# A change to a kernel

A Trainium2 kernel in raw Bass. Each change is traced through the code before it is run; then its result is given, and at the end why.

## The inputs

From the reference program:

~~~python
kernel_name = 'mk_conv_attn_hybrid_d2_conv_nhwc96_1a7204'
~~~

The reference program's inputs, by name, type and shape:

~~~text
x: float32 [16, 64, 64, 96]
L0_conv_W1: float32 [384, 96]
L0_conv_b1: float32 [384]
L0_conv_W2: float32 [96, 384]
L0_conv_b2: float32 [96]
L0_conv_coef: float32 [384, 3]
L1_attn_w1: float32 [192, 96]
L1_attn_bn1_gamma: float32 [192]
L1_attn_bn1_beta: float32 [192]
L1_attn_bn1_mean: float32 [192]
L1_attn_bn1_var: float32 [192]
L1_attn_r: float32 [192, 192]
L1_attn_i: float32 [192, 192]
L1_attn_rb: float32 [192]
L1_attn_ib: float32 [192]
L1_attn_w2: float32 [96, 192]
L1_attn_bn2_gamma: float32 [96]
L1_attn_bn2_beta: float32 [96]
L1_attn_bn2_mean: float32 [96]
L1_attn_bn2_var: float32 [96]
L1_ffn_W1: float32 [384, 96]
L1_ffn_b1: float32 [384]
L1_ffn_W2: float32 [96, 384]
L1_ffn_b2: float32 [96]
~~~

## The kernel

This version passes the check below. Parts that the changes do not touch are left out, as marked.

~~~python
import numpy as np
import concourse.bass as bass
from concourse import mybir
from contextlib import ExitStack
F32 = mybir.dt.float32
F16 = mybir.dt.float16
F8 = mybir.dt.float8e5
ALU = mybir.AluOpType
ACT = mybir.ActivationFunctionType
AX = mybir.AxisListType
IMAGES, SIDE, C = 16, 64, 96
PAIRS = IMAGES // 2
# ... lines 13 to 17 left out
HM = HID0 // 128
CH = 192
BINS = SIDE // 2 + 1
QUAD_H, QUAD_W = 97, 98
BLK = 5
EPS_GN, EPS_LN, EPS_BN = 1e-5, 1e-5, 1e-5
def resample_matrices():
    k = np.arange(-SIDE // 2, SIDE // 2 + 1)
    def up(n):
        at = np.arange(n)[None, :, None] / n - np.arange(SIDE)[:, None, None] / SIDE
        return np.cos(2 * np.pi * k * at).sum(-1) / SIDE
    def down(n):
        weight = np.where(np.abs(k) == SIDE // 2, 0.5, 1.0)
        at = np.arange(SIDE)[None, :, None] / SIDE - np.arange(n)[:, None, None] / n
# ... lines 32 to 37 left out
def fourier_matrices():
    at = np.arange(SIDE)
# ... lines 40 to 46 left out
    fwd = np.zeros((128, BINS, 128))
    back = np.zeros((128, BINS, 128))
    for k1 in range(BINS):
        angle = 2 * np.pi * ((at[:, None] * (k1 + SIDE * at[None, :])) % TOKENS) / TOKENS
        cos, sin = np.cos(angle), np.sin(angle)
        fwd[:, k1, :] = np.block([[cos, -sin], [sin, cos]])
        weight = (0.5 if k1 in (0, SIDE // 2) else 1.0) / SIDE
        back[:, k1, :] = np.block([[cos.T, sin.T], [-sin.T, cos.T]]) * weight
    both = lambda m: np.block([[m, np.zeros_like(m)], [np.zeros_like(m), m]])
    return {"row_fwd": both(row_fwd), "row_back": both(row_back), "col_fwd": fwd, "col_back": back}
# ... lines 57 to 63 left out
def blocks_of(total, size):
    return [(at, min(size, total - at)) for at in range(0, total, size)]
class Steps:
    def __init__(self, sem, base=0):
        self.sem, self.base, self.n = sem, base, 0
    def mark(self, ins):
        ins.then_inc(self.sem, 1)
        self.n += 1
        return self.base + self.n
def conv_layer(nc, x, w, k, t1, inv1, inv2):
    cblocks = blocks_of(C, BLK)
    hblocks = blocks_of(QUAD_H, BLK)
    dblocks = blocks_of(C, 512 // SIDE)
    NA, NB, ND = len(cblocks), len(hblocks), len(dblocks)
# ... lines 78 to 81 left out
    with ctx:
        sb = lambda name, shape, dt=F32: ctx.enter_context(nc.sbuf_tensor("c_" + name, shape, dt))
        pb = lambda name, shape: ctx.enter_context(nc.psum_tensor("c_" + name, shape, F32))
        sem = lambda name: nc.alloc_semaphore("c_" + name)
# ... lines 86 to 92 left out
        w2 = sb("w2", [128, HM, C])
# ... lines 94 to 118 left out
        px = pb("px", [128, 2, 512])
# ... lines 120 to 137 left out
        x_full, x_free = sem("x_full"), sem("x_free")
# ... lines 139 to 141 left out
        PRE = [(up_h, k["up_h"]), (up_w, k["up_w"]), (down_w, k["down_w"]), (down_h, k["down_h"]),
               (row_mean, k["row_mean"]), (image_mean, k["image_mean"]),
               (w1[0:C, :], w["L0_conv_W1_t"]), (w1[C:C + 1, :], w["L0_conv_b1"].rearrange("(o n) -> o n", o=1)),
               (w2, w["L0_conv_W2_t"].rearrange("(m p) c -> p m c", p=128)),
# ... lines 146 to 153 left out
        def _(sp):
            for tile, source in PRE:
                sp.dma_start(full(tile), source).then_inc(loaded, 16)
            with sp.Fori(0, PAIRS) as p:
# ... lines 158 to 162 left out
            sp.wait_ge(t1_stored, 16 * PAIRS + 16)
        @block.gpsimd
        def _(pool):
# ... lines 166 to 169 left out
            pool.sem_inc(t1_stored, 16)
            pool.sem_inc(xl_free, 2)
            pool.wait_ge(ones_set, 3)
            with pool.Fori(0, PAIRS) as p:
# ... lines 174 to 179 left out
            for n, inv in enumerate((inv1, inv2)):
# ... lines 181 to 184 left out
        def _(pe):
# ... lines 186 to 188 left out
            for m in range(HM):
                nc.tensor.matmul(pg[0:QUAD_W, 0:C], c0[:, m, :], w2[:, m, :], start=(m == 0), stop=False)
            nc.tensor.matmul(pg[0:QUAD_W, 0:C], ones[:, :], b2[:, :], start=False, stop=True).then_inc(const_done, 1)
            pe.wait_ge(const_set, 1)
            with pe.Fori(0, PAIRS) as p:
# ... lines 194 to 204 left out
                for c_at, n in cblocks:
                    bank = fill_x()
                    pe.sem_inc(bank_taken, 1)
                    for i in range(n):
                        for b in range(2):
                            half = slice(SIDE * b, SIDE * b + SIDE)
                            last = nc.tensor.matmul(px[half, bank, QUAD_H * i:QUAD_H * (i + 1)],
                                                    xlv[half, c_at + i, :], up_h[half, :], start=True, stop=True)
                    last.then_inc(x_full, 1)
# ... lines 214 to 220 left out
                for b in range(2):
                    half = slice(SIDE * b, SIDE * b + SIDE)
                    def columns_up(i):
                        at, n = hblocks[i]
                        bank = fill_x()
                        if b == 0 and i == 0:
                            pe.wait_ge(x_free, XFILLS * p + NA + 2)
                        for r in range(n):
                            last = nc.tensor.matmul(px[0:C, bank, QUAD_W * r:QUAD_W * (r + 1)],
                                                    y1[half, :, at + r], up_w[half, :], start=True, stop=True)
                        last.then_inc(x_full, 1)
# ... lines 232 to 238 left out
                    def narrow(i):
                        n = hblocks[i][1]
                        bank = fill_v()
                        pe.wait_ge(h_free, 2 * NB * HM * p + HM * (NB * b + i) + 2 * HM)
                        for r in range(n):
                            for m in range(HM):
                                last = nc.tensor.matmul(pv[0:QUAD_W, bank, C * r:C * (r + 1)],
                                                        s[:, i % 2, m, QUAD_W * r:QUAD_W * (r + 1)], w2[:, m, :],
                                                        start=(m == 0), stop=(m == HM - 1))
                        last.then_inc(v_full, 1)
                    columns_up(0)
                    for i in range(NB):
# ... lines 251 to 253 left out
                        if i:
                            narrow(i - 1)
                    narrow(NB - 1)
                    def columns_down(j):
                        at, n = dblocks[j]
                        bank = fill_x()
                        if j == 0:
                            pe.wait_ge(v_free, VFILLS * p + b * (NB + ND) + NB + 2)
                        for i in range(n):
                            last = nc.tensor.matmul(px[0:QUAD_H, bank, SIDE * i:SIDE * (i + 1)], v[:, :, at + i],
                                                    down_w[:, :], start=True, stop=True)
                        last.then_inc(x_full, 1)
                    def rows_down(j):
                        at, n = dblocks[j]
                        bank = fill_v()
                        pe.wait_ge(x_free, XFILLS * p + NA + b * (NB + ND) + NB + j + 3)
                        nc.tensor.matmul(pv[half, bank, 0:n * SIDE], down_h[:, :], z[:, at:at + n, :],
# ... lines 271 to 277 left out
        def _(act):
            act.wait_ge(loaded, 16 * len(PRE))
            act.sem_inc(x_free, 2)
            with act.Fori(0, PAIRS) as p:
                for j, (at, n) in enumerate(cblocks):
                    act.wait_ge(x_full, XFILLS * p + j + 1)
                    ins = nc.scalar.activation(y1[:, at:at + n, :], px[:, j % 2, 0:n * QUAD_H], ACT.Copy)
                    ins.then_inc(x_free, 1)
                    if j == NA - 1:
                        act.sem_inc(xl_free, 1)
                act.wait_ge(gn, GN_STEPS * p + GN_STEPS)
                for b in range(2):
                    first = NA + b * (NB + ND)
                    def normalise(i):
                        n = hblocks[i][1] * QUAD_W
                        act.wait_ge(x_full, XFILLS * p + first + i + 1)
                        nc.scalar.activation(xu[0:C, i % 2, 0:n], px[0:C, (first + i) % 2, 0:n], ACT.Identity,
                                             bias=shift[:, b:b + 1], scale=rstd[:, b:b + 1]).then_inc(x_free, 1)
                    normalise(0)
                    for i in range(NB):
# ... lines 298 to 300 left out
                        for m in range(HM):
                            act.wait_ge(h_full, 2 * NB * HM * p + HM * (NB * b + i) + m + 1)
                            nc.scalar.activation(lin[:, m, 0:n], ph[:, m, 0:n], ACT.Identity,
                                                 bias=coef[:, m, 1:2], scale=coef[:, m, 2:3]).then_inc(lin_ready, 1)
                    for j, (at, n) in enumerate(dblocks):
                        act.wait_ge(x_full, XFILLS * p + first + NB + j + 1)
                        nc.scalar.activation(z[:, at:at + n, :], px[0:QUAD_H, (first + NB + j) % 2, 0:n * SIDE],
                                             ACT.Copy).then_inc(x_free, 1)
        @block.vector
        def _(dve):
            dve.wait_ge(loaded, 16 * len(PRE))
            dve.sem_inc(h_free, HM)
            dve.sem_inc(v_free, 2)
            for inv in (inv1, inv2):
                nc.vector.tensor_scalar(inv[:, :], inv[:, :], EPS_BN, None, ALU.add).then_inc(bn_var, 1)
# ... lines 316 to 319 left out
            with dve.Fori(0, PAIRS) as p:
# ... lines 321 to 326 left out
                dve.sem_inc(xl_free, 1)
                at = step.mark(nc.vector.tensor_reduce(
                    mean[:, :], pg[:, 0:2 * GROUPS].rearrange("p (g o) -> p g o", o=2), AX.X, ALU.add))
                dve.wait_ge(gn, at)
                at = step.mark(nc.vector.tensor_tensor(
                    dev[:, :, :], st[:, :, :, 1], mean[:, :].unsqueeze(2).to_broadcast([128, GROUPS, 2]), ALU.subtract))
                dve.wait_ge(gn, at)
                at = step.mark(nc.vector.tensor_tensor(dev2[:, :, :], dev[:, :, :], dev[:, :, :], ALU.mult))
                dve.wait_ge(gn, at)
                at = step.mark(nc.vector.scalar_tensor_tensor(
                    sp_var[:, :, :], st[:, :, :, 2], 1.0 / (SIDE * GCH / 2), dev2[:, :, :], ALU.mult, ALU.add))
                dve.wait_ge(gn, at)
                at = step.mark(nc.vector.tensor_reduce(sum_var[:, :], sp_var[:, :, :], AX.X, ALU.add))
# ... lines 340 to 345 left out
                step.mark(nc.vector.tensor_scalar(var_eps[:, :], pg[0:C, 66:68], 0.5, EPS_GN, ALU.mult, ALU.add))
                dve.wait_ge(gn_pow, p + 1)
                step.mark(nc.vector.scalar_tensor_tensor(
                    shift[:, :], pg[0:C, 64:66], -1.0, rstd[:, :], ALU.mult, ALU.mult))
                assert step.n == GN_STEPS
                for b in range(2):
                    first = b * (NB + ND)
                    def polynomial(i):
                        n = hblocks[i][1] * QUAD_W
                        for m in range(HM):
                            dve.wait_ge(lin_ready, 2 * NB * HM * p + HM * (NB * b + i) + m + 1)
                            nc.vector.tensor_tensor(s[:, i % 2, m, 0:n], lin[:, m, 0:n], ph[:, m, 0:n],
                                                    ALU.mult).then_inc(h_free, 1)
                    def keep_narrow(i):
                        at, n = hblocks[i]
                        dve.wait_ge(v_full, VFILLS * p + first + i + 1)
                        nc.vector.tensor_tensor(
                            v[:, at:at + n, :],
                            pv[0:QUAD_W, (first + i) % 2, 0:n * C].rearrange("p (r c) -> p r c", c=C),
                            const_v[:, :].unsqueeze(1).to_broadcast([QUAD_W, n, C]), ALU.add).then_inc(v_free, 1)
                    for i in range(NB):
                        polynomial(i)
                        if i:
                            keep_narrow(i - 1)
                    keep_narrow(NB - 1)
# ... lines 371 to 374 left out
                    for j, (at, n) in enumerate(dblocks):
                        dve.wait_ge(v_full, VFILLS * p + first + NB + j + 1)
                        ins = nc.vector.tensor_tensor(
                            resv[:, at:at + n, :], resv[:, at:at + n, :],
                            pv[half, (first + NB + j) % 2, 0:n * SIDE].rearrange("p (c w) -> p c w", w=SIDE), ALU.add)
                        ins.then_inc(v_free, 1)
                        if j == ND - 1:
                            dve.wait_ge(v_free, VFILLS * p + first + NB + ND + 2)
                            dve.sem_inc(res_ready, 1)
LN_W = 8
TR_W = 4
# ... lines 386 to 388 left out
class LayerNorm:
# ... lines 390 to 410 left out
    def centre(self, dve, t, n, base):
        tv = t.rearrange("p (w c) -> p w c", c=C)
        self.nc.vector.tensor_reduce(self.total[:, n % LN_SLOTS, :], tv, AX.X, ALU.add).then_inc(self.summed, 1)
        dve.wait_ge(self.summed, base + n + 1)
        self.nc.vector.scalar_tensor_tensor(
            self.cols(self.d, n), self.total[:, n % LN_SLOTS, :].unsqueeze(2).to_broadcast([128, LN_W, C]), -1.0 / C, tv,
            ALU.mult, ALU.add).then_inc(self.centred, 1)
    def means(self, dve, t, n, base):
        tv = t.rearrange("p (w c) -> p w c", c=C)
        slot = n % LN_SLOTS
        self.nc.vector.tensor_reduce(self.total[:, slot, :], tv, AX.X, ALU.add).then_inc(self.summed, 1)
        dve.wait_ge(self.summed, base + n + 1)
        self.nc.vector.tensor_scalar(self.mean[:, slot, :], self.total[:, slot, :], 1.0 / C, None, ALU.mult)\
            .then_inc(self.averaged, 1)
    def subtract(self, pool, t, n, base):
        pool.wait_ge(self.averaged, base + n + 1)
        self.nc.gpsimd.tensor_tensor(
            self.cols(self.d, n), t.rearrange("p (w c) -> p w c", c=C),
            self.mean[:, n % LN_SLOTS, :].unsqueeze(2).to_broadcast([128, LN_W, C]), ALU.subtract)\
# ... lines 430 to 433 left out
    def variance(self, dve, n, base):
        dve.wait_ge(self.squared, base + n + 1)
        self.nc.vector.tensor_reduce(self.squares[:, n % LN_SLOTS, :], self.cols(self.sq, n), AX.X, ALU.add)\
            .then_inc(self.sq_summed, 1)
        dve.wait_ge(self.sq_summed, base + n + 1)
        self.nc.vector.tensor_scalar(self.var_eps[:, n % LN_SLOTS, :], self.squares[:, n % LN_SLOTS, :], 1.0 / C, EPS_LN,
                                     ALU.mult, ALU.add).then_inc(self.var_ready, 1)
    def scale(self, pool, n, base):
# ... lines 442 to 445 left out
        self.nc.gpsimd.tensor_tensor(
            self.cols(self.xh, n), self.cols(self.d, n),
            self.rstd[:, n % LN_SLOTS, :].unsqueeze(2).to_broadcast([128, LN_W, C]), ALU.mult).then_inc(self.ready, 1)
def attention_rows(nc, w, k, t1, inv1, rows_out):
    LNS = SIDE // LN_W
    STEPS = SIDE // TR_W
    SEGS = SIDE // SEGMENT
    PER_GROUP, PER_SEG = LN_W // TR_W, SEGMENT // TR_W
    U = 2
    NG, NS, NSEG = U * LNS, U * STEPS, U * SEGS
    ctx = ExitStack()
    with ctx:
        sb = lambda name, shape, dt=F32: ctx.enter_context(nc.sbuf_tensor("r_" + name, shape, dt))
        pb = lambda name, shape: ctx.enter_context(nc.psum_tensor("r_" + name, shape, F32))
        sem = lambda name: nc.alloc_semaphore("r_" + name)
# ... lines 461 to 490 left out
        def _(sp):
# ... lines 492 to 504 left out
            with sp.Fori(0, PAIRS // U - 1) as q:
# ... lines 506 to 509 left out
            for g in range(NSEG):
                store(PAIRS // U - 1, g)
            for half in range(2):
                sp.wait_ge(seg_stored[half], 16 * (PAIRS * SEGS // 2 + 1))
        @block.gpsimd
        def _(pool):
# ... lines 516 to 518 left out
            pool.sem_inc(t_read, U)
            for half in range(2):
                pool.sem_inc(seg_stored[half], 16)
            pool.wait_ge(set_up, 2)
            with pool.Fori(0, PAIRS // U) as q:
                for n in range(NG):
                    ln.scale(pool, n, NG * q)
        @block.tensor
        def _(pe):
# ... lines 528 to 530 left out
            def transpose(q, i):
# ... lines 532 to 534 left out
                for j in range(TR_W):
                    at = C * (TR_W * (i % PER_GROUP) + j)
                    last = nc.tensor.transpose(pt[0:C, i % 2, 128 * j:128 * (j + 1)],
                                               ln.xh[:, (i // PER_GROUP) % LN_SLOTS, at:at + C], ident[:, :])
                last.then_inc(t_full, 1)
            def project(q, i):
                pe.wait_ge(t_free, NS * q + i + 3)
                pe.wait_ge(h_ready, NS * q + i + 1)
                for j in range(TR_W):
                    at = CH * (j % 2)
                    last = nc.tensor.matmul(ph[:, j // 2, at:at + CH], tt[:, i % 2, 128 * j:128 * (j + 1)],
                                            w1[:, :], start=True, stop=True)
                last.then_inc(h_full, 1)
            def rows(q, i):
                pe.wait_ge(h_ready, NS * q + i + 2)
                pe.wait_ge(f_free, NS * q + i + 1)
                for j in range(2):
                    at = 2 * CH * j
                    last = nc.tensor.matmul(pf[:, i % 2, j, 0:2 * CH], row_fwd[:, :], h[:, i % 2, at:at + 2 * CH],
                                            start=True, stop=True)
                last.then_inc(f_full, 1)
            def iteration(q, more):
                for i in range(NS):
                    if i + 1 < NS or more:
                        transpose(q, i + 1)
                    if i:
                        rows(q, i - 1)
                    project(q, i)
                rows(q, NS - 1)
            transpose(0, 0)
            with pe.Fori(0, PAIRS // U - 1) as q:
                iteration(q, True)
            iteration(PAIRS // U - 1, False)
        @block.scalar
        def _(act):
            act.sem_inc(t_free, 2)
            act.sem_inc(h_ready, 1)
            act.wait_ge(set_up, 2)
            def keep_tokens(q, i):
                act.wait_ge(t_full, NS * q + i + 1)
                nc.scalar.activation(tt[0:C, i % 2, :], pt[0:C, i % 2, :], ACT.Copy).then_inc(t_free, 1)
            def relu(q, i):
                act.wait_ge(h_full, NS * q + i + 1)
                nc.scalar.activation(h[:, i % 2, :].rearrange("p (j n) -> p j n", j=2), ph[:, :, 0:2 * CH],
                                     ACT.Relu).then_inc(h_ready, 1)
            def iteration(q, more):
                for i in range(NS):
                    n = i // PER_GROUP + LN_AHEAD
                    if i % PER_GROUP == 0 and (n < NG or more):
                        ln.square(act, n, NG * q)
                    if i + 1 < NS or more:
                        keep_tokens(q, i + 1)
                    relu(q, i)
# ... lines 588 to 590 left out
            with act.Fori(0, PAIRS // U - 1) as q:
                iteration(q, True)
            iteration(PAIRS // U - 1, False)
        @block.vector
        def _(dve):
            dve.sem_inc(f_free, 2)
            dve.wait_ge(loaded, 16 * len(PRE))
            nc.vector.tensor_tensor(gamma[:, :], gamma[:, :], inv1[0:C + 1, :], ALU.mult).then_inc(fold, 1)
            dve.wait_ge(fold, 1)
            nc.vector.tensor_tensor(w1[:, :], w1[:, :], gamma[:, :], ALU.mult).then_inc(fold, 1)
            dve.wait_ge(fold, 2)
            last_row = slice(C, C + 1)
            nc.vector.tensor_tensor(w1[last_row, :], beta[last_row, :], w1[last_row, :], ALU.subtract).then_inc(fold, 1)
# ... lines 604 to 609 left out
            def variance(q, n):
                ln.variance(dve, n, NG * q)
                if n % LNS == LNS - 1:
                    dve.sem_inc(t_read, 1)
# ... lines 614 to 621 left out
            def iteration(q, more):
                for i in range(NS):
                    n = i // PER_GROUP + LN_AHEAD
                    statistics = i % PER_GROUP == 0 and (n < NG or more)
                    if statistics:
                        centre(q, n)
                    if i:
                        keep_rows(q, i - 1)
                    if statistics:
                        variance(q, n)
                keep_rows(q, NS - 1)
# ... lines 633 to 635 left out
            with dve.Fori(0, PAIRS // U - 1) as q:
                iteration(q, True)
            iteration(PAIRS // U - 1, False)
def attention_columns(nc, w, k, inv2, rows_in, cols_out):
    KB = [7, 7, 7, 6, 6]
    AT = [sum(KB[:i]) for i in range(len(KB))]
    assert sum(KB) == BINS
    KMAX = max(KB)
    NB = len(KB)
    STEPS = 2 * NB
    where = lambda j: (j // 4, 128 * (j % 4))
    U = 2
    ctx = ExitStack()
    with ctx:
        sb = lambda name, shape, dt=F32: ctx.enter_context(nc.sbuf_tensor("m_" + name, shape, dt))
        pb = lambda name, shape: ctx.enter_context(nc.psum_tensor("m_" + name, shape, F32))
        sem = lambda name: nc.alloc_semaphore("m_" + name)
        fwd = sb("fwd", [128, BINS, 128])
        back = sb("back", [128, BINS, 128])
        gamma2 = sb("gamma2", [C, C])
        shift2 = sb("shift2", [C, C])
        beta2 = sb("beta2", [C, C])
        w2 = sb("w2", [C, U, C])
        r = sb("r", [C, U])
        i_ = sb("i", [C, U])
        rb = sb("rb", [C, U])
        ib = sb("ib", [C, U])
        r2 = sb("r2", [C, U])
        rb2 = sb("rb2", [C, U])
        a = sb("a", [128, 2, BINS, CH])
        a2 = sb("a2", [C, U, KMAX, SIDE])
        b = sb("b", [C, U, KMAX, SIDE])
        e = sb("e", [C, U, KMAX, SIDE])
        top = sb("top", [C, U, KMAX, SIDE])
        plus = sb("plus", [C, U, KMAX, SIDE])
        minus = sb("minus", [C, U, KMAX, SIDE])
        neg = sb("neg", [C, U, KMAX, SIDE])
        f = sb("f", [C, 2, U, KMAX, 2, SIDE])
        g = sb("g", [128, 2, KMAX, C])
        q = sb("q", [128, 2, BINS, C])
        px = pb("px", [128, U, 2, 512])
        pw = pb("pw", [128, 2, 512])
        pq = pb("pq", [128, 2, 512])
        loaded = sem("loaded")
        zeroed = sem("zeroed")
        folded = sem("folded")
# ... lines 682 to 691 stand in the diff
        q_full, q_ready = sem("q_full"), sem("q_ready")
        q_stored = [sem(f"q_stored{n}") for n in range(2)]
        wide = lambda name: w[name].rearrange("(o n) -> o n", o=1).to_broadcast([C, C])
        halves = lambda name: w[name].rearrange("(u c) -> c u", u=U)
        PRE = [(fwd[:, :, :], k["col_fwd"]), (back[:, :, :], k["col_back"]),
               (w2[:, :, :], w["L1_attn_w2_t"].rearrange("(u c) n -> c u n", u=U)),
               (gamma2[:, :], wide("L1_attn_bn2_gamma")), (shift2[:, :], wide("L1_attn_bn2_mean")),
               (beta2[:, :], wide("L1_attn_bn2_beta")),
               (r[:, :], halves("L1_attn_r_diagonal")), (i_[:, :], halves("L1_attn_i_diagonal")),
               (rb[:, :], halves("L1_attn_rb")), (ib[:, :], halves("L1_attn_ib"))]
        block = ctx.enter_context(nc.Block())
        @block.sync
        def _(sp):
            for tile, source in PRE:
                sp.dma_start(tile, source, allow_slow_non_contiguous=True).then_inc(loaded, 16)
            def load(p, n):
                sp.wait_ge(a_read, 2 * p + n + 1)
                rows = rows_in[bass.ds(p, 1), SIDE * n:SIDE * (n + 1), :].rearrange("o r n -> (o r) n")
                sp.dma_start(a[0:SIDE, n, :, :], rows[0:BINS, :].rearrange("r (w c) -> w r c", c=CH))\
                    .then_inc(a_loaded[n], 16)
                sp.dma_start(a[SIDE:128, n, 1:BINS - 1, :], rows[BINS:SIDE, :].rearrange("r (w c) -> w r c", c=CH))\
                    .then_inc(a_loaded[n], 16)
            def store(p, n):
                sp.wait_ge(q_ready, STEPS * p + NB * (n + 1) + 1)
                sp.dma_start(cols_out[bass.ds(p, 1), n, :, :].rearrange("o p n -> (o p) n"), q[:, n, :, :])\
                    .then_inc(q_stored[n], 16)
            for n in range(2):
                load(0, n)
            with sp.Fori(0, PAIRS - 1) as p:
                for n in range(2):
                    load(p + 1, n)
                    store(p, n)
            for n in range(2):
                store(PAIRS - 1, n)
            for n in range(2):
                sp.wait_ge(q_stored[n], 16 * PAIRS + 16)
        @block.gpsimd
        def _(pool):
            for n in range(2):
                for k1 in (0, BINS - 1):
                    nc.gpsimd.memset(a[SIDE:128, n, k1, :], 0.0).then_inc(zeroed, 1)
                    pool.wait_ge(zeroed, 2 * n + (k1 > 0) + 1)
# ... lines 734 to 821 stand in the diff
            nc.vector.tensor_tensor(gamma2[:, :], gamma2[:, :], inv2[0:C, :], ALU.mult).then_inc(top_ready, 1)
            dve.wait_ge(top_ready, 1)
            nc.vector.tensor_tensor(shift2[:, :], shift2[:, :], gamma2[:, :], ALU.mult).then_inc(folded, 1)
            dve.wait_ge(folded, 1)
            nc.vector.tensor_tensor(shift2[:, :], beta2[:, :], shift2[:, :], ALU.subtract)
            for u in range(U):
# ... lines 828 to 872 stand in the diff
    PER_GROUP = LN_W // TR_W
    TOK = TR_W * 128
    U = 2
    NG, NS = U * LNS, U * STEPS
    ctx = ExitStack()
    with ctx:
        sb = lambda name, shape, dt=F32: ctx.enter_context(nc.sbuf_tensor("f_" + name, shape, dt))
        pb = lambda name, shape: ctx.enter_context(nc.psum_tensor("f_" + name, shape, F32))
        sem = lambda name: nc.alloc_semaphore("f_" + name)
        ident = sb("ident", [128, 128])
        row_back = sb("row_back", [128, 128])
        w1f = sb("w1f", [C, HID0])
        w1 = sb("w1", [C, HID0], F8)
        w2f = sb("w2f", [128, HM, C])
        w2 = sb("w2", [128, HM, C], F8)
        b1f = sb("b1f", [128, HM])
        b1 = sb("b1", [128, HM], F8)
        b1q = sb("b1q", [128, HM])
        b2f = sb("b2f", [128, C])
        b2 = sb("b2", [128, C], F8)
        b2q = sb("b2q", [128, C], F16)
        t = sb("t", [128, U, ROW])
        cols = sb("cols", [128, U, ROW])
        ln = LayerNorm(nc, sb, sem)
        xq = sb("xq", [C, 2, TOK], F8)
        y1 = sb("y1", [128, 2, HM, TOK], F16)
        z1 = sb("z1", [128, 2, HM, TOK], F16)
        h = sb("h", [128, 2, HM, TOK], F8)
        y2 = sb("y2", [128, 2, TR_W, C], F16)
        z2 = sb("z2", [128, 2, TR_W, C], F16)
        po = pb("po", [128, 2, 512])
        pt = pb("pt", [128, 2, 512])
        pm = pb("pm", [128, HM, 512])
# ... lines 906 to 930 left out
        def _(sp):
# ... lines 932 to 946 left out
            def store(q, u, half):
                sp.wait_ge(out_ready, NS * q + STEPS * u + STEPS // 2 * (half + 1) + 2)
# ... lines 949 to 955 left out
            with sp.Fori(0, PAIRS // U - 1) as q:
# ... lines 957 to 962 left out
            for u in range(U):
                for half in range(2):
                    store(PAIRS // U - 1, u, half)
            for u in range(U):
                for half in range(2):
                    sp.wait_ge(out_stored[u][half], 16 * (PAIRS // U) + 16)
        @block.gpsimd
        def _(pool):
            nc.gpsimd.memset(ln.power[:, :], -0.5).then_inc(set_up, 1)
            pool.sem_inc(cols_read, U)
            pool.sem_inc(out_ready, 2)
            for u in range(U):
                for half in range(2):
                    pool.sem_inc(out_stored[u][half], 16)
            pool.wait_ge(set_up, 1)
            def subtract(q, n):
                u, at = (n // LNS) % U, LN_W * C * (n % LNS)
                ln.subtract(pool, t[:, u, at:at + LN_W * C], n, NG * q)
            def residual(q, i):
                pool.wait_ge(z2_ready, NS * q + i + 1)
                u, at = i // STEPS, TR_W * C * (i % STEPS)
                part = t[:, u, at:at + TR_W * C].rearrange("p (w c) -> p w c", c=C)
                nc.gpsimd.tensor_tensor(part, part, z2[:, i % 2, :, :], ALU.add).then_inc(out_ready, 1)
            def iteration(q, more):
                for i in range(NS):
                    n = i // PER_GROUP + LN_AHEAD
                    if i % PER_GROUP == 0 and (n < NG or more):
                        subtract(q, n)
                    if i:
                        residual(q, i - 1)
                    if i % PER_GROUP == 1 and (n < NG or more):
                        ln.scale(pool, n, NG * q)
                residual(q, NS - 1)
            for n in range(LN_AHEAD):
                subtract(0, n)
                ln.scale(pool, n, 0)
            with pool.Fori(0, PAIRS // U - 1) as q:
                iteration(q, True)
            iteration(PAIRS // U - 1, False)
        @block.tensor
        def _(pe):
            pe.wait_ge(loaded, 16 * len(PRE))
            pe.wait_ge(fold, 6)
            def rows_back(q, n):
# ... lines 1007 to 1010 left out
                for j in range(PER_GROUP):
                    at = C * (LN_W * (n % LNS) + TR_W * j)
                    last = nc.tensor.matmul(po[:, j, 0:TR_W * C], row_back[:, :], cols[:, u, at:at + TR_W * C],
                                            start=True, stop=True)
                last.then_inc(o_full, 1)
            def transpose(q, i):
# ... lines 1017 to 1019 left out
                for j in range(TR_W):
                    at = C * (TR_W * (i % PER_GROUP) + j)
                    last = nc.tensor.transpose(pt[0:C, i % 2, 128 * j:128 * (j + 1)],
                                               ln.xh[:, (i // PER_GROUP) % LN_SLOTS, at:at + C], ident[:, :])
                last.then_inc(t_full, 1)
            def widen(q, i):
                pe.wait_ge(t_free, NS * q + i + 3)
                pe.wait_ge(m_free, NS * q + i + 1)
                pe.sem_inc(begun, 1)
                for m in range(HM):
                    last = nc.tensor.matmul(pm[:, m, :], w1[:, 128 * m:128 * (m + 1)], xq[:, i % 2, :],
                                            start=True, stop=True)
                last.then_inc(m_full, 1)
            def narrow(q, i):
                pe.wait_ge(h_ready, NS * q + i + 1)
                pe.wait_ge(n_free, NS * q + i + 1)
                pe.sem_inc(begun, 1)
                for j in range(TR_W):
                    for m in range(HM):
                        last = nc.tensor.matmul(pn[:, C * j:C * (j + 1)], h[:, i % 2, m, 128 * j:128 * (j + 1)],
                                                w2[:, m, :], start=(m == 0), stop=(m == HM - 1))
                last.then_inc(n_full, 1)
            def iteration(q, more):
                for i in range(NS):
                    n = i // PER_GROUP + LN_AHEAD
                    widen(q, i)
                    if i + 1 < NS or more:
                        transpose(q, i + 1)
                    if i % PER_GROUP == 0 and (n < NG or more):
                        rows_back(q, n)
                    if i:
                        narrow(q, i - 1)
                narrow(q, NS - 1)
# ... lines 1053 to 1055 left out
            with pe.Fori(0, PAIRS // U - 1) as q:
                iteration(q, True)
            iteration(PAIRS // U - 1, False)
        @block.scalar
        def _(act):
            act.sem_inc(t_free, 2)
            act.sem_inc(m_free, 1)
            act.sem_inc(n_free, 1)
            def keep_tokens(q, i):
                act.wait_ge(t_full, NS * q + i + 1)
                act.sem_inc(begun, 1)
                nc.scalar.activation(xq[:, i % 2, :], pt[0:C, i % 2, :], ACT.Copy, saturate=False)\
                    .then_inc(t_free, 1)
            def accumulate1(q, i):
                act.wait_ge(m_full, NS * q + i + 1)
                nc.scalar.activation(y1[:, i % 2, :, :], pm[:, :, :], ACT.Copy).then_inc(m_free, 1)
            def accumulate2(q, i):
                act.wait_ge(n_full, NS * q + i + 1)
                nc.scalar.activation(y2[:, i % 2, :, :], pn[:, 0:TR_W * C].rearrange("p (w c) -> p w c", c=C),
                                     ACT.Copy).then_inc(n_free, 1)
            def iteration(q, more):
                for i in range(NS):
                    n = i // PER_GROUP + LN_AHEAD
                    accumulate1(q, i)
                    if i % PER_GROUP == 1 and (n < NG or more):
                        ln.square(act, n, NG * q)
                    if i + 1 < NS or more:
                        keep_tokens(q, i + 1)
                    if i:
                        accumulate2(q, i - 1)
                accumulate2(q, NS - 1)
# ... lines 1087 to 1089 left out
            with act.Fori(0, PAIRS // U - 1) as q:
                iteration(q, True)
            iteration(PAIRS // U - 1, False)
        @block.vector
        def _(dve):
            dve.sem_inc(o_free, 1)
# ... lines 1096 to 1099 left out
            nc.vector.tensor_copy(w2[:, :, :], w2f[:, :, :], saturate=False).then_inc(fold, 1)
# ... lines 1101 to 1104 left out
            def attention(q, n):
# ... lines 1106 to 1111 left out
                nc.vector.tensor_tensor(tv, tv, po[:, :, 0:TR_W * C], ALU.add).then_inc(o_free, 1)
                dve.wait_ge(o_free, NG * q + n + 2)
                ln.means(dve, part, n, NG * q)
                if n % LNS == LNS - 1:
                    dve.sem_inc(cols_read, 1)
            def bias1(q, i):
                dve.wait_ge(m_free, NS * q + i + 2)
                for m in range(HM):
                    ins = nc.vector.tensor_scalar(z1[:, i % 2, m, :], y1[:, i % 2, m, :], b1q[:, m:m + 1], 0.0,
                                                  ALU.add, ALU.max)
                ins.then_inc(z1_ready, 1)
                dve.wait_ge(z1_ready, NS * q + i + 1)
                dve.sem_inc(begun, 1)
                nc.vector.tensor_copy(h[:, i % 2, :, :], z1[:, i % 2, :, :], saturate=False).then_inc(h_ready, 1)
            def bias2(q, i):
                dve.wait_ge(n_free, NS * q + i + 2)
                dve.wait_ge(out_ready, NS * q + i + 1)
                nc.vector.tensor_tensor(z2[:, i % 2, :, :], y2[:, i % 2, :, :],
                                        b2q[:, :].unsqueeze(1).to_broadcast([128, TR_W, C]), ALU.add)\
                    .then_inc(z2_ready, 1)
            def iteration(q, more):
                for i in range(NS):
                    n = i // PER_GROUP + LN_AHEAD
                    bias1(q, i)
                    if i % PER_GROUP == 0 and (n < NG or more):
                        attention(q, n)
                    if i:
                        bias2(q, i - 1)
                    if i % PER_GROUP == 1 and (n < NG or more):
                        ln.variance(dve, n, NG * q)
                bias2(q, NS - 1)
# ... lines 1143 to 1145 left out
            with dve.Fori(0, PAIRS // U - 1) as q:
                iteration(q, True)
            iteration(PAIRS // U - 1, False)
def program(nc, x, w, k, out):
    t1 = nc.dram_tensor("t1", (PAIRS, 128, ROW), F32).ap()
    rows = nc.dram_tensor("rows", (PAIRS, 128, SIDE * CH), F32).ap()
    cols = nc.dram_tensor("cols", (PAIRS, 2, 128, BINS * C), F32).ap()
# ... lines 1153 to 1183 left out
~~~

## The check

Each version is built for the chip and then run in the instruction-level simulator with its race detector on. The run must end, and the outputs must be finite and agree with the reference within bounds. A version can fail by a data race, a semaphore race, a deadlock, NaN or inf, wrong values, a read of memory that it has not written, or a refusal by the build. The simulator fills memory that was never written with NaN and refuses most reads of bytes that still belong to an earlier tile.

## Change 1, to the kernel above

~~~diff
--- before.py
+++ after.py
@@ -682,10 +682,10 @@
         a_loaded = [sem(f"a_loaded{n}") for n in range(2)]
         a_read = sem("a_read")
         x_full = sem("x_full")
-        a2_ready, b_ready, e_ready = sem("a2_ready"), sem("b_ready"), sem("e_ready")
+        b_ready, e_ready = sem("b_ready"), sem("e_ready")
         top_ready, minus_ready = sem("top_ready"), sem("minus_ready")
         px_read = sem("px_read")
-        neg_begun = sem("neg_begun")
+        taken = sem("taken")
         neg_ready = sem("neg_ready")
         f_ready = sem("f_ready")
         w_full, g_ready = sem("w_full"), sem("g_ready")
@@ -734,88 +734,95 @@
             pool.sem_inc(a_read, 2)
             for n in range(2):
                 pool.sem_inc(q_stored[n], 16)
-            with pool.Fori(0, PAIRS) as p:
-                for t in range(STEPS):
-                    n = KB[t % NB]
-                    for u in range(U):
-                        pool.wait_ge(minus_ready, U * STEPS * p + U * t + u + 1)
-                        pool.sem_inc(neg_begun, 1)
-                        nc.gpsimd.tensor_scalar(neg[:, u, 0:n, :], minus[:, u, 0:n, :], -1.0, 0.0, ALU.mult, ALU.max)\
-                            .then_inc(neg_ready, 1)
         @block.tensor
         def _(pe):
             pe.wait_ge(loaded, 16 * len(PRE))
             pe.wait_ge(zeroed, 4)
             pe.wait_ge(folded, 2)
-            with pe.Fori(0, PAIRS) as p:
-                def frequencies(t):
-                    image, at, n = t // NB, AT[t % NB], KB[t % NB]
-                    if t % NB == 0:
-                        pe.wait_ge(a_loaded[image], 32 * p + 32)
+            def frequencies(p, t):
+                image, at, n = (t // NB) % 2, AT[t % NB], KB[t % NB]
+                if t % NB == 0:
+                    pe.wait_ge(a_loaded[image], 32 * (p + t // STEPS) + 32)
+                for u in range(U):
+                    pe.wait_ge(px_read, U * STEPS * p + U * t + u + 1)
+                    for j in range(n):
+                        bank, col = where(j)
+                        last = nc.tensor.matmul(px[0:C, u, bank, col:col + 128], a[:, image, at + j, C * u:C * (u + 1)],
+                                                fwd[:, at + j, :], start=True, stop=True)
+                    last.then_inc(x_full, 1)
+            def narrow(p, t):
+                n = KB[t % NB]
+                pe.wait_ge(f_ready, U * STEPS * p + U * (t + 1))
+                pe.wait_ge(g_ready, STEPS * p + t + 1)
+                for j in range(n):
                     for u in range(U):
-                        pe.wait_ge(px_read, U * STEPS * p + U * t + u + 1)
-                        for j in range(n):
-                            bank, col = where(j)
-                            last = nc.tensor.matmul(px[0:C, u, bank, col:col + 128], a[:, image, at + j, C * u:C * (u + 1)],
-                                                    fwd[:, at + j, :], start=True, stop=True)
-                        last.then_inc(x_full, 1)
-                def narrow(t):
-                    n = KB[t % NB]
-                    pe.wait_ge(f_ready, U * STEPS * p + U * (t + 2))
-                    pe.wait_ge(g_ready, STEPS * p + t + 1)
-                    for j in range(n):
-                        for u in range(U):
-                            last = nc.tensor.matmul(pw[:, j // 4, C * (j % 4):C * (j % 4 + 1)], f[:, t % 2, u, j, :, :],
-                                                    w2[:, u, :], start=(u == 0), stop=(u == U - 1))
-                    last.then_inc(w_full, 1)
-                def columns(t):
-                    at, n = AT[t % NB], KB[t % NB]
-                    pe.wait_ge(g_ready, STEPS * p + t + 2)
-                    pe.wait_ge(q_ready, STEPS * p + t + 1)
-                    for j in range(n):
-                        last = nc.tensor.matmul(pq[:, j // 4, C * (j % 4):C * (j % 4 + 1)], back[:, at + j, :],
-                                                g[:, t % 2, j, :], start=True, stop=True)
-                    last.then_inc(q_full, 1)
-                for t in range(STEPS + 2):
-                    if t < STEPS:
-                        frequencies(t)
-                    if 0 < t <= STEPS:
-                        narrow(t - 1)
-                    if t > 1:
-                        columns(t - 2)
+                        last = nc.tensor.matmul(pw[:, j // 4, C * (j % 4):C * (j % 4 + 1)], f[:, t % 2, u, j, :, :],
+                                                w2[:, u, :], start=(u == 0), stop=(u == U - 1))
+                last.then_inc(w_full, 1)
+            def columns(p, t):
+                at, n = AT[t % NB], KB[t % NB]
+                pe.wait_ge(g_ready, STEPS * p + t + 2)
+                pe.wait_ge(q_ready, STEPS * p + t + 1)
+                for j in range(n):
+                    last = nc.tensor.matmul(pq[:, j // 4, C * (j % 4):C * (j % 4 + 1)], back[:, at + j, :],
+                                            g[:, t % 2, j, :], start=True, stop=True)
+                last.then_inc(q_full, 1)
+            def iteration(p, more):
+                for t in range(STEPS):
+                    if t + 1 < STEPS or more:
+                        frequencies(p, t + 1)
+                    narrow(p, t)
+                    if t:
+                        columns(p, t - 1)
+                columns(p, STEPS - 1)
+            frequencies(0, 0)
+            with pe.Fori(0, PAIRS - 1) as p:
+                iteration(p, True)
+            iteration(PAIRS - 1, False)
         @block.scalar
         def _(act):
             act.wait_ge(folded, 2)
             act.sem_inc(g_ready, 1)
-            with act.Fori(0, PAIRS) as p:
-                def spectrum(t):
-                    n = KB[t % NB]
-                    for u in range(U):
-                        count = U * STEPS * p + U * t + u
-                        act.wait_ge(x_full, count + 1)
-                        act.wait_ge(f_ready, count + 1)
-                        if t % NB == NB - 1 and u == U - 1:
-                            act.sem_inc(a_read, 1)
-                        first = px[0:C, u, :, :].rearrange("c o (k s) -> c (o k) s", s=128)[:, 0:n, :]
-                        real, imag = first[:, :, 0:SIDE], first[:, :, SIDE:128]
-                        nc.scalar.activation(a2[:, u, 0:n, :], real, ACT.Identity, bias=rb2[:, u:u + 1],
-                                             scale=r2[:, u:u + 1]).then_inc(a2_ready, 1)
-                        nc.scalar.activation(b[:, u, 0:n, :], imag, ACT.Abs, scale=i_[:, u:u + 1]).then_inc(b_ready, 1)
-                        nc.scalar.activation(e[:, u, 0:n, :], real, ACT.Identity, bias=ib[:, u:u + 1],
-                                             scale=i_[:, u:u + 1]).then_inc(e_ready, 1)
-                def keep_narrow(t):
-                    act.wait_ge(w_full, STEPS * p + t + 1)
-                    for o, (at, n) in enumerate(blocks_of(KB[t % NB], 4)):
-                        ins = nc.scalar.activation(g[:, t % 2, at:at + n, :], pw[:, o, 0:n * C], ACT.Copy)
-                    ins.then_inc(g_ready, 1)
-                for t in range(STEPS + 1):
-                    if t < STEPS:
-                        spectrum(t)
-                    if t:
-                        keep_narrow(t - 1)
+            def spectrum(p, t):
+                n = KB[t % NB]
+                for u in range(U):
+                    count = U * STEPS * p + U * t + u
+                    act.wait_ge(x_full, count + 1)
+                    act.wait_ge(taken, count + 1)
+                    if t % NB == NB - 1 and u == U - 1:
+                        act.sem_inc(a_read, 1)
+                    first = px[0:C, u, :, :].rearrange("c o (k s) -> c (o k) s", s=128)[:, 0:n, :]
+                    real, imag = first[:, :, 0:SIDE], first[:, :, SIDE:128]
+                    nc.scalar.activation(a2[:, u, 0:n, :], real, ACT.Identity, bias=rb2[:, u:u + 1],
+                                         scale=r2[:, u:u + 1])
+                    nc.scalar.activation(b[:, u, 0:n, :], imag, ACT.Abs, scale=i_[:, u:u + 1]).then_inc(b_ready, 1)
+                    nc.scalar.activation(e[:, u, 0:n, :], real, ACT.Identity, bias=ib[:, u:u + 1],
+                                         scale=i_[:, u:u + 1]).then_inc(e_ready, 1)
+            def negative(p, t):
+                n = KB[t % NB]
+                for u in range(U):
+                    act.wait_ge(minus_ready, U * STEPS * p + U * t + u + 1)
+                    nc.scalar.activation(neg[:, u, 0:n, :], minus[:, u, 0:n, :], ACT.Relu, scale=-1.0)\
+                        .then_inc(neg_ready, 1)
+            def keep_narrow(p, t):
+                act.wait_ge(w_full, STEPS * p + t + 1)
+                for o, (at, n) in enumerate(blocks_of(KB[t % NB], 4)):
+                    ins = nc.scalar.activation(g[:, t % 2, at:at + n, :], pw[:, o, 0:n * C], ACT.Copy)
+                ins.then_inc(g_ready, 1)
+            def iteration(p, more):
+                for t in range(STEPS):
+                    if t + 1 < STEPS or more:
+                        spectrum(p, t + 1)
+                        negative(p, t + 1)
+                    keep_narrow(p, t)
+            spectrum(0, 0)
+            negative(0, 0)
+            with act.Fori(0, PAIRS - 1) as p:
+                iteration(p, True)
+            iteration(PAIRS - 1, False)
         @block.vector
         def _(dve):
-            dve.sem_inc(f_ready, U)
+            dve.sem_inc(taken, U)
             dve.sem_inc(px_read, U)
             dve.sem_inc(q_ready, 1)
             dve.wait_ge(loaded, 16 * len(PRE))
@@ -828,45 +835,52 @@
                 nc.vector.tensor_tensor(w2[:, u, :], w2[:, u, :], gamma2[:, :], ALU.mult)
             nc.vector.tensor_scalar(r2[:, :], r[:, :], 2.0, None, ALU.mult)
             nc.vector.tensor_scalar(rb2[:, :], rb[:, :], 2.0, None, ALU.mult).then_inc(folded, 1)
-            with dve.Fori(0, PAIRS) as p:
-                def combine(t):
-                    n = KB[t % NB]
-                    for u in range(U):
-                        count = U * STEPS * p + U * t + u
-                        imag = px[0:C, u, :, :].rearrange("c o (k s) -> c (o k) s", s=128)[:, 0:n, SIDE:128]
-                        dve.wait_ge(b_ready, count + 1)
-                        nc.vector.scalar_tensor_tensor(top[:, u, 0:n, :], a2[:, u, 0:n, :], 0.5, b[:, u, 0:n, :],
-                                                       ALU.mult, ALU.add).then_inc(top_ready, 1)
-                        dve.wait_ge(e_ready, count + 1)
-                        nc.vector.scalar_tensor_tensor(minus[:, u, 0:n, :], imag, r[:, u:u + 1], e[:, u, 0:n, :],
-                                                       ALU.mult, ALU.subtract).then_inc(minus_ready, 1)
-                        nc.vector.scalar_tensor_tensor(plus[:, u, 0:n, :], imag, r[:, u:u + 1], e[:, u, 0:n, :],
-                                                       ALU.mult, ALU.add).then_inc(px_read, 1)
-                        dve.wait_ge(top_ready, count + 2)
-                        nc.vector.scalar_tensor_tensor(f[:, t % 2, u, 0:n, 0, :], top[:, u, 0:n, :], 0.0,
-                                                       a2[:, u, 0:n, :], ALU.max, ALU.max)
-                        dve.wait_ge(px_read, count + U + 1)
-                        dve.wait_ge(neg_ready, count + 1)
-                        nc.vector.scalar_tensor_tensor(f[:, t % 2, u, 0:n, 1, :], plus[:, u, 0:n, :], 0.0,
-                                                       neg[:, u, 0:n, :], ALU.max, ALU.subtract).then_inc(f_ready, 1)
-                def keep_columns(t):
-                    image, at = t // NB, AT[t % NB]
-                    if t % NB == 0:
-                        dve.wait_ge(q_stored[image], 16 * p + 16)
-                    dve.wait_ge(q_full, STEPS * p + t + 1)
-                    if t % NB == 0:
-                        nc.vector.tensor_tensor(q[0:SIDE, image, 0, :], pq[0:SIDE, 0, 0:C], shift2[0:SIDE, :], ALU.add)
-                        nc.vector.tensor_copy(q[SIDE:128, image, 0, :], pq[SIDE:128, 0, 0:C])
-                    for o, (first, n) in enumerate(blocks_of(KB[t % NB], 4)):
-                        skip = 1 if t % NB == 0 and o == 0 else 0
-                        ins = nc.vector.tensor_copy(q[:, image, at + first + skip:at + first + n, :],
-                                                    pq[:, o, skip * C:n * C].rearrange("p (k c) -> p k c", c=C))
-                    ins.then_inc(q_ready, 1)
-                for t in range(STEPS + 2):
-                    if t < STEPS:
-                        combine(t)
-                    if t > 1:
-                        keep_columns(t - 2)
+            def combine(p, t):
+                n = KB[t % NB]
+                for u in range(U):
+                    count = U * STEPS * p + U * t + u
+                    imag = px[0:C, u, :, :].rearrange("c o (k s) -> c (o k) s", s=128)[:, 0:n, SIDE:128]
+                    dve.wait_ge(b_ready, count + 1)
+                    nc.vector.scalar_tensor_tensor(top[:, u, 0:n, :], a2[:, u, 0:n, :], 0.5, b[:, u, 0:n, :],
+                                                   ALU.mult, ALU.add).then_inc(top_ready, 1)
+                    dve.wait_ge(e_ready, count + 1)
+                    nc.vector.scalar_tensor_tensor(minus[:, u, 0:n, :], imag, r[:, u:u + 1], e[:, u, 0:n, :],
+                                                   ALU.mult, ALU.subtract).then_inc(minus_ready, 1)
+                    nc.vector.scalar_tensor_tensor(plus[:, u, 0:n, :], imag, r[:, u:u + 1], e[:, u, 0:n, :],
+                                                   ALU.mult, ALU.add).then_inc(px_read, 1)
+                    dve.wait_ge(top_ready, count + 2)
+                    nc.vector.scalar_tensor_tensor(f[:, t % 2, u, 0:n, 0, :], top[:, u, 0:n, :], 0.0,
+                                                   a2[:, u, 0:n, :], ALU.max, ALU.max).then_inc(taken, 1)
+                for u in range(U):
+                    count = U * STEPS * p + U * t + u
+                    dve.wait_ge(px_read, count + U + 1)
+                    dve.wait_ge(neg_ready, count + 1)
+                    nc.vector.scalar_tensor_tensor(f[:, t % 2, u, 0:n, 1, :], plus[:, u, 0:n, :], 0.0,
+                                                   neg[:, u, 0:n, :], ALU.max, ALU.subtract).then_inc(f_ready, 1)
+            def keep_columns(p, t):
+                image, at = t // NB, AT[t % NB]
+                if t % NB == 0:
+                    dve.wait_ge(q_stored[image], 16 * p + 16)
+                dve.wait_ge(q_full, STEPS * p + t + 1)
+                if t % NB == 0:
+                    nc.vector.tensor_tensor(q[0:SIDE, image, 0, :], pq[0:SIDE, 0, 0:C], shift2[0:SIDE, :], ALU.add)
+                    nc.vector.tensor_copy(q[SIDE:128, image, 0, :], pq[SIDE:128, 0, 0:C])
+                for o, (first, n) in enumerate(blocks_of(KB[t % NB], 4)):
+                    skip = 1 if t % NB == 0 and o == 0 else 0
+                    ins = nc.vector.tensor_copy(q[:, image, at + first + skip:at + first + n, :],
+                                                pq[:, o, skip * C:n * C].rearrange("p (k c) -> p k c", c=C))
+                ins.then_inc(q_ready, 1)
+            def iteration(p, more):
+                for t in range(STEPS):
+                    if t + 1 < STEPS or more:
+                        combine(p, t + 1)
+                    if t:
+                        keep_columns(p, t - 1)
+                keep_columns(p, STEPS - 1)
+            combine(0, 0)
+            with dve.Fori(0, PAIRS - 1) as p:
+                iteration(p, True)
+            iteration(PAIRS - 1, False)
 def finish(nc, w, k, t1, cols_in, out):
     LNS = SIDE // LN_W
     STEPS = SIDE // TR_W
~~~

### Trace

1. The diff, in order.
 - Semaphores: `a2_ready` and `neg_begun` go, `taken` comes.
 - Pool: the loop that wrote `neg` goes, with its `minus_ready` wait and `neg_ready` increment.
 - PE: `frequencies` runs one step ahead, across pairs. Its image becomes `(t // NB) % 2`, the `a_loaded` count gains `t // STEPS`, and narrow's `f_ready` constant drops by U.
 - ACT: `spectrum` waits on `taken` instead of `f_ready`, a new `negative` writes `neg`, and the loop is skewed.
 - DVE: initial 2 goes to `taken` instead of `f_ready`. The first f write increments `taken`, the second f write moves into its own u loop, and the loop is skewed.

2. Removed names. The whole of this function's engine code is printed. `a2_ready` was never waited on, since `top` waited on `b_ready`. `neg_begun` was only incremented. Both are gone from all printed uses, so no name is left undefined.

 With `a2_ready` gone, who tells DVE that a2 is written? ACT issues a2, then b with `.then_inc(b_ready, 1)`, and DVE waits `b_ready, count + 1`. The Trainium skill's PSUM page calls the ScalarE and VectorE queues strict FIFO, and b follows a2 there. Closed by the b increment.

3. Is `taken` strong enough to let spectrum overwrite a2, b and e? `taken` starts at 2, and f0 of count c brings it to c+3. Spectrum at count 2 (t=1, u=0) needs 3, which is f0 of count 0. That f0 reads a2 and top, and has waited `top_ready, count + 2`. `top_ready` is 1 after the gamma2 fold, so top of count 0 makes it 2. The reads of a2 and b are therefore over.

 The buffer e is read by plus, and f0 does not wait for plus. Spectrum also waits `x_full` 3, and PE issued that work only after `px_read` 3. `px_read` starts at 2 and plus of count 0 brings 3, so plus has completed. The chain plus, `px_read`, `x_full`, spectrum covers e. Middle trip p=3, t=4, u=1: count 69 needs `taken` 70, which is f0 of count 67, same u. Closed.

4. px banks. U*2 = 4 banks, u=0 in the first pair and u=1 in the second. PE rewrites a u only after plus two counts back. Plus waited for `e_ready`, whose writer is ACT's last reader of px. ACT on u=1 beside DVE or PE on u=0 touches other banks. No bank conflict.

5. `neg` on ACT. `ACT.Relu, scale=-1.0` gives max(-minus, 0), as the Pool instruction did. Both operands are fp32 SBUF tiles [C, n, SIDE] starting at partition 0, legal for ACT. An immediate scale is allowed by the Trainium skill's ScalarE page. That page lists relu as filler in every set, so values hold.

 Is minus written first? `minus_ready, count + 1` says so. Can ACT overwrite `neg` before f1 two counts back has read it? In DVE order, f1 of count 0 and count 1 end combine(0), and minus of count 2 comes in combine(1). Its increment to 3 is what ACT awaits. VectorE is strict FIFO and its next operation waits for the pipeline to empty, so the f1 read is over. Can DVE overwrite minus too soon? f1 of count 0 waited `neg_ready` 1, which is ACT's completed read, before combine(1) begins. Closed both ways.

6. The split second loop. f1 for u waits `px_read, count + U + 1`. Count 0 needs 3, and the value may already be 4 because plus of u=1 has run, which is only stronger. The writer is DVE alone, so no foreign increment satisfies it. Plus of the next step is issued after both f1s, so `plus[:, u]` survives.

7. `f_ready` counts. It starts at 0. narrow(0,0) needs U*1 = 2, f1 of both u. For p=1, t=0 it needs 22: twenty from pair 0 and two from combine(0, 10). At the end, p=7, t=9 needs 160, the total. The f0 halves precede their f1 on the same queue.

 f slots: f0 of step t overwrites what narrow(t-2) read. PE order is freq(t+1), narrow(t), columns(t-1), so freq(t) follows narrow(t-2). `x_full`(t) reaches f0 through spectrum and `b_ready`. Matmuls complete in program order per the Trainium skill's TensorE page. At the wrap, freq(0,10) follows narrow(8), both slot 0, and freq(1,1) follows narrow(0,9), both slot 1. Closed.

8. Loads. freq(0,10) has image 0 and needs `a_loaded[0]` 64. load(1,0) needs `a_read` 3, given by spectrum(0,4), u=1, after its `x_full`. SP reaches load(1,0) directly after load(0,1), so nothing circular. freq(p=1, t=5) needs `a_loaded[1]` 64; load(1,1) follows store(0,0), which needs `q_ready` 6, keep_columns(0,4). For pair 2, load(2,0) follows store(0,1), `q_ready` 11, which is reached before freq(1,10) is due. The wait for 32 passed before load(1,0) could add more, because that load hangs on PE's later `x_full`. Sixteen `a_read` increments still occur, as t=10 gives t % NB = 0.

9. Skew as a possible deadlock. Trip t:
 - PE: freq(t+1), narrow(t), columns(t-1).
 - ACT: spectrum(t+1), negative(t+1), keep_narrow(t).
 - DVE: combine(t+1), keep_columns(t-1).

 freq(t+1) needs plus(t), from an earlier DVE trip. negative(t+1) needs only DVE's first loop, which needs spectrum, and f1 then gets `neg_ready`. Spectrum u=1 needs `taken` from the step before, not f1. narrow(t) needs f1(t) and keep_narrow(t-1), both earlier trips. columns(t-1) needs `q_ready` t, which is keep_columns(t-2).

 At t=9: combine(10) does not need columns(8). Then keep_columns(8), columns(9) with `g_ready` 11 from keep_narrow(9), and keep_columns(9). DVE in the next pair starts only after that, and PE's columns(9) is not behind anything of the next pair. The tail with `more` False skips step 10. Counts line up, no cycle.

10. g, pw and pq. keep_narrow(t) writes slot t%2 after `w_full` t+1; narrow(t) follows columns(t-2) on PE, so the old reads are done, and columns(8), (9) precede the next narrow(0). narrow(t) waits `g_ready` t+1 before rewriting pw. columns(t) waits `q_ready` t+1 before rewriting pq. q is guarded by `q_stored` 16p+16, and store(p-1, image) is reachable. Closed.

11. Weighing. No fault remains. The riskiest new access is ACT overwriting e after `taken`, which does not itself cover plus; it is closed by `pe.wait_ge(px_read, U * STEPS * p + U * t + u + 1)` ahead of the matmuls whose `x_full` spectrum awaits. The second riskiest is the rewrite of `neg`, closed by minus following f1 on DVE. The forecast is that the run ends with the same values.

Verdict before the run: it passes the check (chance of passing: 90 in 100).

### Result

The version failed with a data race.

~~~text
RaceCondition: Single-core race (core 0)
WRITE(m_plus) without proper synchronization with prior op READ(m_plus) which is DVE instruction #2207, but this WRITE is only synchronized with DVE instructions through #2205.
Prior Instruction I-7824 : DVE TensorScalarPtr wait:S[m_neg_ready]>=1 out=[dt.float32@m_f_set+64:[[3584, 96], [128, 7], [1, 64]]] in=[dt.float32@m_plus_set:[[896, 96], [1, 448]], 0, dt.float32@m_neg_set:[[896, 96], [1, 448]]] op0=AluOpType.max reverse0=False op1=AluOpType.subtract reverse1=False apply_transpose=False is_tensor_scalar_addr=False is_scalar_tensor_tensor=True is_tensor_tensor_scan=False negate_second_output=False  update:S[m_f_ready]++1
Current Instruction I-7841 : DVE TensorScalarPtr out=[dt.float32@m_plus_set:[[896, 96], [1, 448]]] in=[dt.float32@m_px_set+64:[[2048, 96], [128, 7], [1, 64]], dt.float32@m_r_set:[[2, 96], [1, 1]], dt.float32@m_e_set:[[896, 96], [1, 448]]] op0=AluOpType.mult reverse0=False op1=AluOpType.add reverse1=False apply_transpose=False is_tensor_scalar_addr=False is_scalar_tensor_tensor=True is_tensor_tensor_scan=False negate_second_output=False  update:S[m_px_read]++1
~~~

## Trying a fix

The message sets `plus` being written by DVE (I-7841) against its read by DVE #2207, I-7824, the second `f` write of count 0: it waits `neg_ready` 1 and updates `f_ready`. The write is synchronized only through #2205, two instructions before that read. Before the change, `spectrum` waited on `f_ready`, so `b_ready` carried the read's completion back to DVE. Now it waits on `taken`, incremented by the first `f` write, and splitting the u loop puts the second write later still. Trace step 6 took issue order for completion. The same gap leaves `neg`: `minus_ready` 3 does not prove that count 0's read of `neg` ended. A repair must make DVE await both second `f` writes before the next `minus` and `plus`. A wait closing `combine` serves both tiles, whereas one at its head would need target 0 at step 0.

~~~diff
--- before.py
+++ after.py
@@ -858,4 +858,5 @@
                     nc.vector.scalar_tensor_tensor(f[:, t % 2, u, 0:n, 1, :], plus[:, u, 0:n, :], 0.0,
                                                    neg[:, u, 0:n, :], ALU.max, ALU.subtract).then_inc(f_ready, 1)
+                dve.wait_ge(f_ready, U * STEPS * p + U * (t + 1))
             def keep_columns(p, t):
                 image, at = t // NB, AT[t % NB]
~~~

After `combine(0, 0)` the wait needs 2, exactly its two increments; `combine(0, 10)` needs 22 and the last step 160. The next `plus` then follows completed reads, and the next `minus_ready` increment carries that order to ACT before it rewrites `neg`. Each awaited write needs `neg_ready`, which needs only the first u loop, so no cycle appears. Top, `a2`, `b` and `e` stay covered by `taken`. The remaining risk is a later hidden race in the skewed loops. Chance of passing: 90 in 100.

The patched version passed the check.

The run confirms that the wait cures the `plus` race; the patched version was not run on a chip. It orders more than the fault needs: `keep_columns` and the next `top` and `minus` now wait too. "A repair must make DVE await both second `f` writes before the next `minus` and `plus`" is false: each `plus[:, u]` needs only its own u's write. "The same gap leaves `neg`" is also false: the later `minus` increment covers it, as `b_ready` covers `a2`.

## Why change 1 failed

The deciding rule, from the message, is that DVE issue order alone does not clear an earlier read. Before the change the protection ran through ACT: `act.wait_ge(f_ready, count + 1)` stood before the write of `e`, and DVE waited on `e_ready` ahead of `plus`.

On a chip harm is unlikely (not run): the measured stale cases on the Trainium skill's VectorE page are reads after writes, and other DVE operations lie between.

The trace in hindsight. Step 6 failed: "Plus of the next step is issued after both f1s, so `plus[:, u]` survives." The printed code showed the gap. After the change only PE's `narrow` waits on `f_ready`. Following the waits of the count 2 `plus` backwards reaches `taken` 3 and, through DVE's own earlier waits, `px_read` 4, but not the second write of count 0. The same kernel puts waits between dependent DVE instructions throughout, for example `dve.wait_ge(top_ready, count + 2)`.

Step 3 recounted `taken` correctly for `a2` and `b` and closed `e` through `px_read`, but did not ask what else the removed `f_ready` wait had protected. Step 5 leaned on VectorE's pipeline emptying, which that skill page calls no data-visibility fence. Its conclusion for `neg` holds all the same, because ACT waits on the increment of a later `minus` on the DVE queue.

Step 9's "PE's columns(9) is not behind anything of the next pair" is false: `frequencies(p, 10)`, the first step of the next pair, stands ahead of it on PE. No cycle follows, since the load that this step needs was shown in step 8 to be reachable.

Step 11's closures of `e` and `neg` hold, but its "No fault remains" rests on step 6 and is false. Its remark that `taken` does not itself cover `plus` is false too: the first `f` write follows `plus` of the same u on the DVE queue, so its increment covers that read, as the later `minus` increment covers the read of `neg`. The counts in steps 7 and 8 hold. The patched version leaves them as they are.

To carry over. When a wait is moved from an operation's last increment to an earlier one, list every buffer the old wait released, including those the same engine rewrites. For each, find an increment by the last reader, or by a later compute instruction on the reader's engine, that the next writer waits for, directly or through a chain. Between compute instructions outside TensorE, queue order without such a wait or an explicit drain is not enough for the check, even on one engine.
